# A change to a kernel

A Trainium2 kernel in Tile for eight cores. Each change is traced through the code before it is run; then its result is given, and at the end why.

## The inputs

From the reference program:

~~~python
kernel_name = 'mk_adj_preln_d1_adj_r2_b4b1c4'
_drawn_inputs = setup_float32
def setup_float32(seed: int=0):
    np.random.seed(seed)
    _w = jnp.asarray
    def _rec_inputs():
        import jax
        import jax.numpy as jnp
        _gk = jax.random.key(0)
        x = 7.22e-05 + 1 * jax.random.normal(jax.random.fold_in(_gk, 1), (8, 2048, 128), jnp.float32)
        _a = jax.random.bernoulli(jax.random.fold_in(_gk, 2), 0.00390625, (2048, 2048))
        _a = jnp.logical_or(_a, jnp.swapaxes(_a, -1, -2))
        _a = jnp.logical_or(_a, jnp.eye(2048, dtype=bool))
        _af = _a.astype(jnp.float32)
        _af = _af * jax.random.uniform(jax.random.fold_in(_gk, 3), (2048, 2048), jnp.float32, 0.05, 0.119748)
        adj = _af
        return (x, adj)
    x, adj = _rec_inputs()
    def _L0_gnn_setup():
        import jax, jax.numpy as jnp
        import numpy as np
        B, N, F_IN, F_OUT = (8, 2048, 128, 128)
        key = jax.random.key(0)
        k1, k2, k3 = jax.random.split(key, 3)
        H = jax.random.normal(k1, (B, N, F_IN), dtype=jnp.float32)
        W = jax.random.normal(k2, (F_IN, F_OUT), dtype=jnp.float32) * (1.0 / np.sqrt(F_IN))
        A = jax.random.normal(k3, (N, N), dtype=jnp.float32) * (1.414 * np.sqrt(2.0 / (N + N)))
        return {'H': H, 'W': W, 'A': A}
    _L0_gnn_all = _L0_gnn_setup()
    _L0_gnn_in = {k: v for k, v in _L0_gnn_all.items() if k in ('W',)}
    del _L0_gnn_all
    return {'x': x, 'adj': adj, 'L0_gnn_W': _L0_gnn_in['W']}
def setup_float32(seed=0):
    import zlib
    import numpy as np
    out = dict(_drawn_inputs(seed))
    spreads = {}
    factors = {}
    for name, (base, spread) in spreads.items():
        noise = np.random.default_rng([zlib.crc32(name.encode()), seed]).standard_normal(out[name].shape)
        drawn = base * np.exp(spread * noise) if base else spread * noise
        out[name] = jnp.asarray(drawn.astype(out[name].dtype))
    for name, factor in factors.items():
        out[name] = (out[name] * factor).astype(out[name].dtype)
    return out
def setup_inputs():
    return {k: jnp.asarray(v).astype(jnp.bfloat16) for k, v in setup_float32(0).items()}
~~~

## The kernel

This version passes the check below.

~~~python
from concourse import bass, mybir
from concourse.libnrt import (
    PhysicalAddress,
    get_dma_mask_from_physical,
    logical_to_physical_core_id,
)
from concourse.masks import make_identity
BF = mybir.dt.bfloat16
F32 = mybir.dt.float32
ALU = mybir.AluOpType
ACTF = mybir.ActivationFunctionType
ET = mybir.EngineType
P = 128
R = 8
F = 128
EPS = 1e-5
NG = 4
NT = 16
SEND = [(0, 1), (1, 1), (2, 2), (4, 1), (5, 1), (6, 1), (7, 1)]
COL_LOADS = [(0, 4), (4, 4), (8, 4), (12, 2), (14, 2)]
GROUPS = [(2 * i, 2) for i in range(7)] + [(14, 1), (15, 1)]
OUT_CHUNKS = [(b, 1) for b in range(8)]
O_SEM = list(range(8))
B_BANK = [4, 5, 6, 0, 1, 3, 4, 2, None]
MEAN_BANKS = [(0, 1), (2,), (1,), (3,)]
W_BANK = [3, 2, 2, 1]
T_BANK = [None, 4, 2, 0]
OUT_BANKS = [(4, 5), (6, 0), (3, 4), (5, 2), (6, 0), (1, 3), (4, 5), (2, 6)]
def input_shard_spec():
    return {"x": (None, ("core_a", "core_b", "hbm"), None)}
def kernel(tc, ins, outs):
    nc = tc.nc
    with (
        tc.tile_pool(name="const", bufs=1) as const,
        tc.tile_pool(name="sb", bufs=1) as sb,
        tc.tile_pool(name="work", bufs=2) as work,
        tc.tile_pool(name="ps", bufs=1, space=bass.MemoryType.PSUM) as ps,
        tc.manual_schedule(engines={ET.PE, ET.DVE, ET.Activation, ET.Pool, ET.SP}),
    ):
        body(tc, nc, ins, outs, const, sb, work, ps)
def body(tc, nc, ins, outs, const, sb, work, ps):
    x, adj, w = ins["x"], ins["adj"], ins["L0_gnn_W"]
    out = outs[0]
    gath = [
        sb.tile([P, 8, nb * 256], BF, name=f"gath{g}") for g, (_, nb) in enumerate(SEND)
    ]
    dall = sb.tile([P, 8, 2], F32, name="dall")
    recv = [
        sb.tile([P, R, nb * 256], BF, name=f"recv{k}")
        for k, (_, nb) in enumerate(OUT_CHUNKS)
    ]
    xs = [sb.tile([P, 2, 256], BF, name=f"xs{c}") for c in range(NG)]
    wt = const.tile([P, F], BF, name="wt")
    cs = [sb.tile([P, n, 256], BF, name=f"cs{k}") for k, (_, n) in enumerate(COL_LOADS)]
    rs = [sb.tile([P, 2048], BF, name=f"rs{j}") for j in range(2)]
    zero = const.tile([P, 512], BF, name="zero")
    ones = const.tile([P, 1], BF, name="ones")
    avg = const.tile([P, 1], BF, name="avg")
    epst = const.tile([P, 1], F32, name="epst")
    tiny = const.tile([P, 1], F32, name="tiny")
    ident = const.tile([P, P], BF, name="ident")
    center = const.tile([P, P], BF, name="center")
    mine = [sb.tile([P, 2, 2, F], BF, name=f"mine{c}") for c in range(NG)]
    def load_x(c, eng):
        eng.dma_start(
            out=xs[c][:],
            in_=x[2 * c : 2 * c + 2].rearrange("b (p j) f -> p b (j f)", j=2),
        )
    load_x(0, nc.scalar)
    load_x(1, nc.scalar)
    nc.scalar.dma_start(out=wt[:], in_=w[:, :])
    nc.scalar.preload_act_table(ACTF.Sqrt)
    nc.vector.memset(zero[:], 0.0)
    nc.vector.memset(ones[:], 1.0)
    nc.vector.memset(avg[:], 1.0 / F)
    nc.vector.memset(epst[:], EPS)
    nc.vector.memset(tiny[:], 2e-38)
    nk = len(OUT_CHUNKS)
    ns = len(SEND)
    cc_cm = tc.collective(
        replica_groups=[list(range(R))],
        shared_outs=[g[:] for g in gath] + [dall[:]] + [r[:] for r in recv],
        sems=ns + 1 + max(O_SEM) + 1 + 2,
    )
    with cc_cm as cc:
        sem_g = cc.sems[:ns]
        sem_d = cc.sems[ns]
        sem_o = [cc.sems[ns + 1 + i] for i in O_SEM]
        sem_sent, sem_far = cc.sems[-2:]
        make_identity(nc, ident[:])
        nc.vector.tensor_scalar(center[:], ident[:], -1.0 / F, None, ALU.add)
        pid = nc.sync.partition_id()
        arow = adj[bass.ds(pid * 256, 256), :].rearrange("(p j) m -> j p m", j=2)
        acol = adj[:, bass.ds(pid * 256, 256)].rearrange("(p t) n -> p t n", t=NT)
        for j in range(2):
            nc.sync.dma_start(out=rs[j][:], in_=arow[j])
        for k, (t0, n) in enumerate(COL_LOADS):
            nc.sync.dma_start(out=cs[k][:], in_=acol[:, t0 : t0 + n, :])
        load_x(2, nc.sync)
        load_x(3, nc.sync)
        bank = [ps.tile([P, 512], F32, name=f"bank{i}") for i in range(7)]
        small = ps.tile([P, 512], F32, name="small")
        pts, xTs, hTs, sqs, phs, pvs = [{} for _ in range(6)]
        def s1(c):
            xv = xs[c][:].rearrange("p b (j f) -> p (b j) f", j=2)
            pt = (bank[T_BANK[c]] if c else small)[:, 0:256]
            pt = pt.bitcast(BF).rearrange("p (t q) -> p t q", t=4)
            for t in range(4):
                nc.tensor.transpose(pt[:, t, :], xv[:, t, :], ident[:])
            pts[c] = pt
        def s1_out(c):
            xT = work.tile([P, 4, P], BF, name="xT")
            nc.vector.tensor_copy(xT[:], pts[c])
            xTs[c] = xT
        pcs = {}
        def s2_mm(c):
            pcs[c] = [
                bank[i][:].rearrange("p (t q) -> p t q", t=4) for i in MEAN_BANKS[c]
            ]
            for pc in pcs[c]:
                nc.tensor.matmul(pc, center[:], xTs[c][:], start=True, stop=True)
        def s2_relu(c, eng):
            hT = work.tile([P, 4, P], BF, name="hT")
            if eng is nc.scalar:
                nc.scalar.activation(hT[:], pcs[c][0], ACTF.Relu)
            else:
                nc.vector.tensor_scalar(hT[:], pcs[c][0], 0.0, None, ALU.max)
            hTs[c] = hT
        def s2_sq(c):
            sq = work.tile([P, 4, P], BF, name="sq")
            nc.scalar.activation(sq[:], pcs[c][-1], ACTF.Square)
            sqs[c] = sq
        def s3_var(c):
            pv = small[:, 4 + 4 * c : 8 + 4 * c]
            for t in range(4):
                nc.tensor.matmul(
                    pv[:, t : t + 1], sqs[c][:, t, :], avg[:], start=True, stop=True,
                    skip_group_check=True,
                )
        def s3_w(c):
            ph = bank[W_BANK[c]][:].rearrange("p (t f) -> p t f", t=4)
            for t in range(4):
                nc.tensor.matmul(ph[:, t, :], hTs[c][:, t, :], wt[:], start=True, stop=True)
            phs[c] = ph
        def s3_rstd(c):
            rstd = work.tile([P, 4, 1], F32, name="rstd")
            std = work.tile([P, 4], F32, name="std")
            nc.scalar.activation(
                std[:], small[:, 4 + 4 * c : 8 + 4 * c], ACTF.Sqrt, bias=epst[:]
            )
            nc.vector.reciprocal(rstd[:, :, 0], std[:])
            pvs[c] = rstd
        def s3_out(c, halves=1, eng=None):
            rstd = pvs[c]
            mv = mine[c][:].rearrange("p b j f -> p (b j) f")
            if eng is not None:
                for t in range(4):
                    eng.activation(mv[:, t], phs[c][:, t], ACTF.Copy, scale=rstd[:, t])
                return
            n = 4 // halves
            for i in range(halves):
                ts = slice(n * i, n * i + n)
                nc.vector.tensor_tensor(
                    mv[:, ts], phs[c][:, ts], rstd[:, ts].to_broadcast([P, n, F]), ALU.mult,
                )
        def bcast_g(g):
            b0, nb = SEND[g]
            c, o = b0 // 2, b0 % 2
            cc.remote_dma_broadcast_einops(
                gath[g][:], mine[c][:, o : o + nb].rearrange("p b j f -> p (b j f)"),
                remote_sem=sem_g[g], local_sem=sem_sent,
                repeat="R (a e) g -> S (R a) e g", sizes={"a": 16},
            )
            cc.wait_inc(sem_g[g], 16, acquire=[gath[g][:]])
        def warm(dst, n, cols=512):
            for _ in range(n):
                nc.tensor.matmul(
                    dst[:, :cols], zero[:, :P], zero[:, :cols], start=True, stop=True
                )
        bn = sb.tile([P, NT, 2, P], BF, name="bn")
        pbs = [None] * len(GROUPS)
        def b_rows(i, js=(0, 1)):
            t0, n = GROUPS[i]
            if js[0] == 0:
                b = small[:, 256:] if i == 8 else bank[B_BANK[i]][:, : 256 * n]
                pbs[i] = b.rearrange("p (u j q) -> p u j q", u=n, j=2)
            for jn in js:
                for u in range(n):
                    nc.tensor.matmul(
                        pbs[i][:, u, jn, :],
                        rs[jn][:].rearrange("q (p t) -> q t p", t=NT)[:, t0 + u, :],
                        ident[:], start=u == 0 and jn == 0, stop=False,
                        skip_group_check=True,
                    )
        def b_cols(i):
            t0, n = GROUPS[i]
            pb = pbs[i]
            for u in range(n):
                t = t0 + u
                k = max(j for j, (s0, _) in enumerate(COL_LOADS) if s0 <= t)
                nc.tensor.matmul(
                    pb[:, u, :, :], ident[:],
                    cs[k][:, t - COL_LOADS[k][0], :].rearrange("p (q j) -> p j q", j=2),
                    start=False, stop=True, skip_group_check=True,
                )
            if i % 2 == 0 and i < 8 or i == 8:
                nc.scalar.activation(bn[:, t0 : t0 + n], pb, ACTF.Relu)
            else:
                nc.vector.tensor_scalar(bn[:, t0 : t0 + n], pb, 0.0, None, ALU.max)
        pd = bank[6][:, 0:2]
        def degree(i):
            t0, n = GROUPS[i]
            for t in range(t0, t0 + n):
                for jn in range(2):
                    nc.tensor.matmul(
                        pd[:, jn : jn + 1], bn[:, t, jn, :], ones[:],
                        start=t == 0 and jn == 0, stop=t == NT - 1,
                        skip_group_check=True,
                    )
        warm(small, 4)
        s1(0)
        s1(1)
        s1_out(0)
        s1_out(1)
        warm(bank[1], 1, 256)
        s2_mm(0)
        s2_relu(0, nc.vector)
        s2_sq(0)
        s2_mm(1)
        s2_sq(1)
        for i in range(3):
            b_rows(i, (0,))
        s3_var(0)
        s3_w(0)
        s3_rstd(0)
        s2_relu(1, nc.scalar)
        b_rows(3, (0,))
        s3_out(0)
        bcast_g(0)
        b_rows(4, (0,))
        b_rows(8, (0,))
        s3_var(1)
        s3_rstd(1)
        for i in (0, 1, 2, 3, 4, 8):
            b_rows(i, (1,))
        s3_w(1)
        s3_out(1)
        b_cols(0)
        b_cols(1)
        b_rows(5)
        b_cols(2)
        b_cols(3)
        b_rows(7)
        b_rows(6)
        b_cols(4)
        for i in range(5, 9):
            b_cols(i)
        for i in range(9):
            degree(i)
        s1(2)
        dis = sb.tile([P, 2], F32, name="dis")
        ndis = sb.tile([P, 2], F32, name="ndis")
        dsq = sb.tile([P, 2], F32, name="dsq")
        nc.scalar.activation(dsq[:], pd, ACTF.Sqrt, bias=tiny[:])
        nc.vector.reciprocal(dis[:], dsq[:])
        cc.remote_dma_broadcast_einops(
            dall[:], dis[:], remote_sem=sem_d, local_sem=sem_sent,
            repeat="R (a e) j -> S (R a) e j", sizes={"a": 16},
        )
        cc.wait_inc(sem_d, 16, acquire=[dall[:]])
        bcast_g(1)
        bcast_g(2)
        s1_out(2)
        s1(3)
        s2_mm(2)
        bs = sb.tile([P, NT, 2, P], BF, name="bs")
        res = [
            sb.tile([P, nb, 2, F], BF, name=f"res{k}") for k, (_, nb) in enumerate(OUT_CHUNKS)
        ]
        def scale_b(ts):
            for t in ts:
                dsc = dall[:, t // 2, t % 2 : t % 2 + 1]
                if t in (1, 8, 13):
                    nc.scalar.activation(bs[:, t], bn[:, t], ACTF.Copy, scale=dsc)
                elif t in (5, 10):
                    nc.gpsimd.tensor_scalar(bs[:, t], bn[:, t], dsc, None, ALU.mult)
                else:
                    nc.vector.tensor_scalar(bs[:, t], bn[:, t], dsc, None, ALU.mult)
        scale_b((1,))
        s2_relu(2, nc.scalar)
        s2_sq(2)
        s1_out(3)
        s2_mm(3)
        nc.vector.tensor_scalar(ndis[:], dis[:], -1.0, None, ALU.mult)
        def chunk(k, hooks=None, mid=None, before_fold=None):
            b0, nb = OUT_CHUNKS[k]
            c, o = b0 // 2, b0 % 2
            g = max(i for i, (s0, _) in enumerate(SEND) if s0 <= b0)
            go = b0 - SEND[g][0]
            gv = gath[g][:].rearrange("p e (b j f) -> p e b j f", b=SEND[g][1], j=2)
            xv = xs[c][:].rearrange("p b (j f) -> p b j f", j=2)
            po = [bank[i][:, :F].rearrange("p (b f) -> p b f", b=nb) for i in OUT_BANKS[k]]
            tk = work.tile([P, nb, 2, F], F32, name=f"t{nb}")
            def mm(t, jn):
                nc.tensor.matmul(
                    po[jn], bs[:, t, jn, :], gv[:, t // 2, go : go + nb, t % 2, :],
                    start=t == 0, stop=t == NT - 1,
                )
            def fold(jn):
                nc.vector.scalar_tensor_tensor(
                    tk[:, :, jn, :], po[jn], ndis[:, jn : jn + 1],
                    mine[c][:, o : o + nb, jn, :], ALU.mult, ALU.add,
                )
            def finish(js):
                nc.vector.scalar_tensor_tensor(
                    res[k][:, :, js, :], tk[:, :, js, :], 0.0, xv[:, o : o + nb, js, :],
                    ALU.max, ALU.add,
                )
            if hooks is not None:
                for t in range(NT):
                    for jn in range(2):
                        mm(t, jn)
                    if t in hooks:
                        hooks[t]()
                before_fold()
                fold(0)
                fold(1)
                finish(slice(0, 2))
            else:
                for jn in range(2):
                    for t in range(NT):
                        mm(t, jn)
                    fold(jn)
                    finish(slice(jn, jn + 1))
                    if jn == 0 and mid is not None:
                        mid()
        def arms(engines):
            for arm in tc.SwitchCoreId(engines):
                rank = arm.logical % R
                base = arm.logical - rank
                phys = [
                    logical_to_physical_core_id(base + q, arm.node_id_4, trn_type="TRN2")
                    for q in range(R)
                ]
                masks = [get_dma_mask_from_physical(phys[q], phys[0]) for q in range(R)]
                yield rank, masks, PhysicalAddress.from_phys(phys[0])
        def send(k, rank, masks, dst, js=slice(0, 2)):
            cc.remote_dma_fused([
                bass.RemoteDMATransfer(
                    dma_engine_mask=masks[rank],
                    srcs=[res[k][:, 0, js, :]],
                    dsts=[bass.Dst(
                        recv[k][:, rank, :].rearrange("p (j f) -> p j f", j=2)[:, js, :],
                        rid=dst.rid, pnc=dst.pnc,
                        write_sem=(sem_far if k == nk - 1 and rank >= 4 else sem_o[k]).sem,
                    )],
                )
            ], local_sem=sem_sent)
        def hook():
            s3_var(2)
            s3_w(2)
            s3_rstd(2)
            s2_relu(3, nc.scalar)
            s2_sq(3)
        def mid1():
            s3_var(3)
            s3_w(3)
            s3_rstd(3)
            s3_out(3, 2)
        def send_early(near, far):
            for rank, masks, dst in arms([ET.Pool]):
                ks = near if rank < 4 else far
                if rank and ks:
                    for k in ks:
                        send(k, rank, masks, dst)
        scale_b([t for t in range(NT) if t != 1])
        chunk(0, {7: hook}, before_fold=lambda: (s3_out(2, 2), bcast_g(3), bcast_g(4)))
        chunk(1, mid=mid1)
        send_early((0, 1), (0,))
        bcast_g(5)
        chunk(2)
        send_early((2,), (1,))
        bcast_g(6)
        chunk(3)
        send_early((3,), (2, 3))
        for k in range(4, nk):
            chunk(k)
        for rank, masks, dst in arms([ET.Pool, ET.SP]):
            if rank == 0:
                near = sum(m.bit_count() for m in masks[1:4])
                far = sum(m.bit_count() for m in masks[4:])
                for k in range(nk):
                    ov = out[k].rearrange("(r p j) f -> p r (j f)", r=R, p=P)
                    nc.sync.dma_start(out=ov[:, 0], in_=res[k][:, 0].rearrange("p j f -> p (j f)"))
                    if k < nk - 1:
                        if O_SEM.index(O_SEM[k]) == k:
                            ks = [i for i in range(nk) if O_SEM[i] == O_SEM[k]]
                            cc.wait_inc(
                                sem_o[k], (near + far) * (len(ks) if k < 4 else 2), acquire=[recv[i][:] for i in ks]
                            )
                        nc.sync.dma_start(out=ov[:, 1:], in_=recv[k][:, 1:])
                    else:
                        cc.wait_inc(sem_o[k], 2 * near, acquire=[recv[k][:, 1:4]])
                        nc.sync.dma_start(out=ov[:, 1:4], in_=recv[k][:, 1:4])
                        cc.wait_inc(sem_far, 2 * far, acquire=[recv[k][:, 4:]])
                        nc.sync.dma_start(out=ov[:, 4:], in_=recv[k][:, 4:])
                cc.wait_inc(
                    sem_sent, (ns + 1) * nc.gpsimd.remote_dma_broadcast_local_sem_inc,
                    acquire_for_writing=[m[:] for m in mine] + [dis[:]], block_collective=True,
                )
            else:
                for k in range(4, nk):
                    for j in range(2):
                        send(k, rank, masks, dst, slice(j, j + 1))
                cc.wait_inc(
                    sem_sent,
                    (ns + 1) * nc.gpsimd.remote_dma_broadcast_local_sem_inc
                    + (4 + 2 * (nk - 4)) * masks[rank].bit_count(),
                    acquire_for_writing=[m[:] for m in mine] + [dis[:]] + [r[:] for r in res],
                    block_collective=True,
                )
~~~

## The check

Each version is built for the chip and then run in the instruction-level simulator with its race detector on. The run must end, and the outputs must be finite and agree with the reference within bounds. A version can fail by a data race, a semaphore race, a deadlock, NaN or inf, wrong values, a read of memory that it has not written, or a refusal by the build. The simulator fills memory that was never written with NaN and refuses most reads of bytes that still belong to an earlier tile. Tile gives a tile its slot at its first write; tiles of one tag take their slots in the order in which the code first writes them, while other ready work may be reordered; a deadlock over slots is found when the kernel is built.

## Change 1, to the kernel above

~~~diff
--- before.py
+++ after.py
@@ -61,6 +61,10 @@
     ident = const.tile([P, P], BF, name="ident")
     center = const.tile([P, P], BF, name="center")
     mine = [sb.tile([P, 2, 2, F], BF, name=f"mine{c}") for c in range(NG)]
+    x_last = sb.tile([P, 2, F], BF, name="x_last")
+    mine_last = sb.tile([P, 2, F], BF, name="mine_last")
+    ndis_last = sb.tile([P, 2], F32, name="ndis_last")
+    res_last = sb.tile([P, 2, F], BF, name="res_last")
     def load_x(c, eng):
         eng.dma_start(
             out=xs[c][:],
@@ -80,13 +84,13 @@
     cc_cm = tc.collective(
         replica_groups=[list(range(R))],
         shared_outs=[g[:] for g in gath] + [dall[:]] + [r[:] for r in recv],
-        sems=ns + 1 + max(O_SEM) + 1 + 2,
+        sems=ns + 1 + max(O_SEM) + 1 + 3,
     )
     with cc_cm as cc:
         sem_g = cc.sems[:ns]
         sem_d = cc.sems[ns]
         sem_o = [cc.sems[ns + 1 + i] for i in O_SEM]
-        sem_sent, sem_far = cc.sems[-2:]
+        sem_sent, sem_near, sem_far = cc.sems[-3:]
         make_identity(nc, ident[:])
         nc.vector.tensor_scalar(center[:], ident[:], -1.0 / F, None, ALU.add)
         pid = nc.sync.partition_id()
@@ -98,6 +102,11 @@
             nc.sync.dma_start(out=cs[k][:], in_=acol[:, t0 : t0 + n, :])
         load_x(2, nc.sync)
         load_x(3, nc.sync)
+        for i in range(2):
+            nc.sync.dma_start(
+                out=x_last[64 * i : 64 * i + 64],
+                in_=x[7].rearrange("(h q i) f -> i q h f", h=2, i=2)[i],
+            )
         bank = [ps.tile([P, 512], F32, name=f"bank{i}") for i in range(7)]
         small = ps.tile([P, 512], F32, name="small")
         pts, xTs, hTs, sqs, phs, pvs = [{} for _ in range(6)]
@@ -334,6 +343,30 @@
                     finish(slice(jn, jn + 1))
                     if jn == 0 and mid is not None:
                         mid()
+        def to_last_order(dst, src):
+            for h in range(2):
+                for i in range(2):
+                    nc.sync.dma_start(
+                        out=dst[64 * i : 64 * i + 64, h], in_=src[64 * h : 64 * h + 64, i]
+                    )
+        def last_chunk():
+            k = nk - 1
+            g = len(SEND) - 1
+            gv = gath[g][:].rearrange("p e (j f) -> p e j f", j=2)
+            tk = work.tile([P, 2, F], F32, name="t_last")
+            for h in range(2):
+                po = bank[OUT_BANKS[k][h]][:, :F]
+                for t in range(NT):
+                    nc.tensor.matmul(
+                        po, bs[:, t, :, 64 * h : 64 * h + 64], gv[:, t // 2, t % 2, :],
+                        start=t == 0, stop=t == NT - 1,
+                    )
+                nc.vector.scalar_tensor_tensor(
+                    tk[:, h], po, ndis_last[:, h : h + 1], mine_last[:, h], ALU.mult, ALU.add,
+                )
+                nc.vector.scalar_tensor_tensor(
+                    res_last[:, h], tk[:, h], 0.0, x_last[:, h], ALU.max, ALU.add,
+                )
         def arms(engines):
             for arm in tc.SwitchCoreId(engines):
                 rank = arm.logical % R
@@ -344,6 +377,21 @@
                 ]
                 masks = [get_dma_mask_from_physical(phys[q], phys[0]) for q in range(R)]
                 yield rank, masks, PhysicalAddress.from_phys(phys[0])
+        def send_last(h, rank, masks, dst):
+            bits = [b for b in range(16) if masks[rank] >> b & 1]
+            half = len(bits) // 2
+            sem = sem_o[nk - 1] if h == 0 else sem_far if rank >= 4 else sem_near
+            cc.remote_dma_fused([
+                bass.RemoteDMATransfer(
+                    dma_engine_mask=sum(1 << b for b in bits[half * i : half * i + half]),
+                    srcs=[res_last[64 * i : 64 * i + 64, h]],
+                    dsts=[bass.Dst(
+                        recv[nk - 1][64 * h : 64 * h + 64, rank, F * i : F * i + F],
+                        rid=dst.rid, pnc=dst.pnc, write_sem=sem.sem,
+                    )],
+                )
+                for i in range(2)
+            ], local_sem=sem_sent)
         def send(k, rank, masks, dst, js=slice(0, 2)):
             cc.remote_dma_fused([
                 bass.RemoteDMATransfer(
@@ -352,7 +400,7 @@
                     dsts=[bass.Dst(
                         recv[k][:, rank, :].rearrange("p (j f) -> p j f", j=2)[:, js, :],
                         rid=dst.rid, pnc=dst.pnc,
-                        write_sem=(sem_far if k == nk - 1 and rank >= 4 else sem_o[k]).sem,
+                        write_sem=sem_o[k].sem,
                     )],
                 )
             ], local_sem=sem_sent)
@@ -379,43 +427,57 @@
         send_early((0, 1), (0,))
         bcast_g(5)
         chunk(2)
+        to_last_order(ndis_last, ndis)
+        to_last_order(mine_last, mine[3][:, 1])
         send_early((2,), (1,))
         bcast_g(6)
         chunk(3)
         send_early((3,), (2, 3))
-        for k in range(4, nk):
+        for k in range(4, nk - 1):
             chunk(k)
-        for rank, masks, dst in arms([ET.Pool, ET.SP]):
+        last_chunk()
+        for rank, masks, dst in arms([ET.Pool, ET.SP, ET.Activation]):
             if rank == 0:
                 near = sum(m.bit_count() for m in masks[1:4])
                 far = sum(m.bit_count() for m in masks[4:])
-                for k in range(nk):
+                for k in range(nk - 1):
                     ov = out[k].rearrange("(r p j) f -> p r (j f)", r=R, p=P)
                     nc.sync.dma_start(out=ov[:, 0], in_=res[k][:, 0].rearrange("p j f -> p (j f)"))
-                    if k < nk - 1:
-                        if O_SEM.index(O_SEM[k]) == k:
-                            ks = [i for i in range(nk) if O_SEM[i] == O_SEM[k]]
-                            cc.wait_inc(
-                                sem_o[k], (near + far) * (len(ks) if k < 4 else 2), acquire=[recv[i][:] for i in ks]
-                            )
-                        nc.sync.dma_start(out=ov[:, 1:], in_=recv[k][:, 1:])
-                    else:
-                        cc.wait_inc(sem_o[k], 2 * near, acquire=[recv[k][:, 1:4]])
-                        nc.sync.dma_start(out=ov[:, 1:4], in_=recv[k][:, 1:4])
-                        cc.wait_inc(sem_far, 2 * far, acquire=[recv[k][:, 4:]])
-                        nc.sync.dma_start(out=ov[:, 4:], in_=recv[k][:, 4:])
+                    if O_SEM.index(O_SEM[k]) == k:
+                        ks = [i for i in range(nk) if O_SEM[i] == O_SEM[k]]
+                        cc.wait_inc(
+                            sem_o[k], (near + far) * (len(ks) if k < 4 else 2),
+                            acquire=[recv[i][:] for i in ks],
+                        )
+                    nc.sync.dma_start(out=ov[:, 1:], in_=recv[k][:, 1:])
+                k = nk - 1
+                ov = out[k].rearrange("(r h q j) f -> h q r (j f)", r=R, h=2, q=64)
+                own = out[k][0 : 2 * P].rearrange("(h q i) f -> h i q f", h=2, i=2)
+                for h in range(2):
+                    for i in range(2):
+                        nc.scalar.dma_start(out=own[h, i], in_=res_last[64 * i : 64 * i + 64, h])
+                rv = [recv[k][64 * h : 64 * h + 64] for h in range(2)]
+                cc.wait_inc(sem_o[k], near + far, acquire=[rv[0][:, 1:]])
+                nc.sync.dma_start(out=ov[0][:, 1:], in_=rv[0][:, 1:])
+                cc.wait_inc(sem_near, near, acquire=[rv[1][:, 1:4]])
+                nc.sync.dma_start(out=ov[1][:, 1:4], in_=rv[1][:, 1:4])
+                cc.wait_inc(sem_far, far, acquire=[rv[1][:, 4:]])
+                nc.sync.dma_start(out=ov[1][:, 4:], in_=rv[1][:, 4:])
                 cc.wait_inc(
                     sem_sent, (ns + 1) * nc.gpsimd.remote_dma_broadcast_local_sem_inc,
                     acquire_for_writing=[m[:] for m in mine] + [dis[:]], block_collective=True,
                 )
             else:
-                for k in range(4, nk):
+                for k in range(4, nk - 1):
                     for j in range(2):
                         send(k, rank, masks, dst, slice(j, j + 1))
+                for h in range(2):
+                    send_last(h, rank, masks, dst)
                 cc.wait_inc(
                     sem_sent,
                     (ns + 1) * nc.gpsimd.remote_dma_broadcast_local_sem_inc
                     + (4 + 2 * (nk - 4)) * masks[rank].bit_count(),
-                    acquire_for_writing=[m[:] for m in mine] + [dis[:]] + [r[:] for r in res],
+                    acquire_for_writing=[m[:] for m in mine] + [dis[:]] + [r[:] for r in res]
+                    + [res_last[:]],
                     block_collective=True,
                 )
~~~

### Trace

1. The diff, in order.
 - New `sb` tiles `x_last`, `mine_last`, `ndis_last` and `res_last`.
 - One more collective semaphore, with `sem_near` inserted.
 - Two SP loads into `x_last`.
 - `to_last_order` makes four SP copies per call.
 - `last_chunk` replaces `chunk(7)` on banks 2 and 6, with work tag `t_last`.
 - `send_last` sends in halves `h`, with two transfers per call.
 - `send` loses its `sem_far` case.
 - The final arms gain Activation; waits and output DMAs for k = 7 are rewritten, and the drain list gains `res_last`.

2. Semaphore indices. ns = 7 and `max(O_SEM) + 1` = 8, so 7 + 1 + 8 + 3 = 19 semaphores. `sem_g` is 0..6, `sem_d` is 7, `sem_o` is 8..15, and `cc.sems[-3:]` is 16..18. No index is shared.

3. Row order. A core's local row is 2p + j. With p = 64h + q and j = i it is 128h + 2q + i, which is what `"(h q i) f"` spells with q = 64. The load writes `x_last[64i + q, h, :]` from that row: source `[64, 2, 128]`, destination `[64, 2, 128]`. i = 0 fills partitions 0-63 and i = 1 fills 64-127, so every byte is written before `last_chunk` reads it. The local shard has 256 rows, since `input_shard_spec` splits dim 1 over eight cores.

4. `to_last_order`. For h = 0, i = 1 it writes `dst[64:128, 0]` from `src[0:64, 1]`; for h = 1, i = 0 it writes `dst[0:64, 1]` from `src[64:128, 0]`. All four quadrants are covered, with the same map as step 3. For `ndis` each side is 64 partitions of one fp32; for `mine[3][:, 1]` it is `[64, 128]` bf16. Batch 7 has c = 3, o = 1, so the source is right. Partitions move along dim 0 only, which is the form the Trainium skill's DMA page requires. A partition-only access pattern for `ndis_last[..., h]` is new here; whether the builder wants an explicit last dim is not printed.

5. Is the source ready? `ndis` is written by `nc.vector.tensor_scalar(ndis[:], ...)` before `chunk(0)`. `mine[3]` is written by `s3_out(3, 2)` in `mid1`, inside `chunk(1)`. The copies follow `chunk(2)` in program order, and they are ordinary tile accesses, so their waits are generated. Could SP holding on them close a cycle? The producers are DVE work needing PE and earlier gathers, and the broadcasts those gathers need precede the copies in the code. Nothing printed there reads what these SP copies write except `last_chunk`, which is later.

6. `last_chunk` operands. The stationary operand is `bs[:, t, :, 64h : 64h + 64]`, shape `[128, 2, 64]`, that is 128 columns in order (i, q). Output partition 64i + q therefore holds node p = 64h + q, j = i, matching `x_last`, `mine_last` and `ndis_last[:, h]`. The moving operand `gv[:, t // 2, t % 2, :]` is `[128, 128]` from `gath[6]`, whose width is 256, so `(j f)` gives j = 2. t = 0 reads e 0, j 0; t = 7 reads e 3, j 1; t = 15 reads e 7, j 1. `start` falls at 0 and `stop` at 15.
 The two-dim stationary pattern steps 128 and then 1 element inside the partition, which the Trainium skill's SBUF page allows for an operand's later dims. The passing code has multi-dim moving operands and a stepped stationary one (`rs` through `"q (p t) -> q t p"`), but no two-dim stationary one, so a stricter shape check in the builder remains an open doubt.

7. PSUM. h = 0 uses bank 2, h = 1 bank 6. Chunks 4, 5 and 6 use (6, 0), (1, 3) and (4, 5). Bank 2's previous user is chunk 3's jn = 1, bank 6's is chunk 4's jn = 0; the folds that read them are tracked on the same tiles. Each group opens with its own `start` in a bank with no other open group. In the fold only `po` comes from PSUM; the other operands are SBUF tiles starting at partition 0, so there is neither a second PSUM input nor a quadrant mismatch. The finish has two SBUF inputs, both at partition 0.

8. Tags and space. `t_last` has one allocation of 1 KiB with two slots; the new `sb` tiles add about 1.5 KiB. Large tiles are 32 KiB gathers, 32 KiB receives and 8 KiB each for `cs`, `rs`, `bn` and `bs`, well under the limit.

9. `send_last` data. The source `res_last[64i : 64i + 64, h]` goes to `recv[7][64h : 64h + 64, rank, 128i : 128i + 128]`, both `[64, 128]`. The columns are (j f) with j = i, so receiver partition 64h + q holds rows of node p. All four (h, i) pairs fill the slot, without overlap.

10. `send_last` counts. Let m be the mask's bit count. Two transfers of m // 2 bits each give m increments per h when m is even. Then h = 0 gives `sem_o[7]` a total of near + far, h = 1 gives `sem_near` near from ranks 1..3 and `sem_far` far from 4..7, exactly the three waits. Each wait asks for its semaphore's full total, so no other subset of increments can meet it.
 With odd m one bit would be dropped and the wait would starve. `get_dma_mask_from_physical` is not printed, so m is unknown; the split into two halves presumes an even count.

11. Local drain. Early sends: 4 per rank, near (0, 1), (2), (3), far (0), (1), (2, 3). Then k = 4, 5, 6 twice gives 6, and `send_last` gives 2, total 12. The constant is 4 + 2 * 4 = 12 times m. It agrees.

12. `send` without its far case. It is now called for k <= 6 only, where the old condition was false. For k = 4..6 the wait is 2 * (near + far), met by two sends per rank.

13. Rank 0's output. `ov[0][:, 1:]` is `[64, 7, 256]`, equal to `rv[0][:, 1:]`. `ov[1]` is split 1:4 and 4:, each behind its own wait with the matching acquire. `own[h, i]` takes 64 rows 128h + 2q + i from `res_last[64i.., h]`. The four own writes and three others cover `out[7]` once, with no overlapping bytes. ACT issues the own writes and is now in the arm's engine list.

14. `res[7]` is never written now, yet the drain lists `r[:] for r in res`. Is that a read of unwritten bytes? It stands in `acquire_for_writing`, which by its name claims the tile for writing; no instruction reads `res[7]`, since rank 0's loop stops at `nk - 1` and `send` never gets k = 7. How that call treats a slotless tile is not printed.

15. Weighing. No count, index or shape contradicts another. Open points are m's parity, the partition-only pattern for `ndis_last[..., h]`, the two-dim stationary pattern and the unwritten `res[7]` in the drain, none shown to fail. The riskiest new access is the receive of h = 1, closed by `cc.wait_inc(sem_near, near, ...)` and `cc.wait_inc(sem_far, far, ...)`. The forecast is a pass.

Verdict before the run: it passes the check (chance of passing: 66 in 100).

### Result

The version was refused by the build.

~~~text
AssertionError: matmul: the stationary operand (lhsT) lowers to [[4096, 128], [128, 2], [1, 64]], which must be a [K, M] pattern with exactly one free dimension (got 3 dims including the partition dim); slice or rearrange lhsT so its free dims merge (the compiler back end: "RHS AP can only have one free dimension")
~~~

## Trying a fix

The message's `[[4096, 128], [128, 2], [1, 64]]` is `bs[:, t, :, 64 * h : 64 * h + 64]` in `last_chunk`: one `bs` row holds 16 * 2 * 128 = 4096 elements, `j` steps 128, and only 64 adjacent columns are taken. The two free dims cannot merge, which the matmul requires; step 6 of the trace left exactly this as a doubt. The passing `bs[:, t, jn, :]` and the stepped `rs` slice each have one free dim. A repair can supply the 128 columns (j, q) of each half with a single step. Reordering `bs` itself as (h, j, q) would split the column run of chunks 0 to 6, and interleaving j would change every `_last` row order. A second tile in half-major order leaves both users intact. No other stationary operand has this shape.

~~~diff
--- before.py
+++ after.py
@@ -284,4 +284,5 @@
         s2_mm(2)
         bs = sb.tile([P, NT, 2, P], BF, name="bs")
+        bs_last = sb.tile([P, 2, 2 * NT, 64], BF, name="bs_last")
         res = [
             sb.tile([P, nb, 2, F], BF, name=f"res{k}") for k, (_, nb) in enumerate(OUT_CHUNKS)
@@ -359,5 +360,6 @@
                 for t in range(NT):
                     nc.tensor.matmul(
-                        po, bs[:, t, :, 64 * h : 64 * h + 64], gv[:, t // 2, t % 2, :],
+                        po, bs_last[:, h, 2 * t : 2 * t + 2, :].rearrange("p j q -> p (j q)"),
+                        gv[:, t // 2, t % 2, :],
                         start=t == 0, stop=t == NT - 1,
                     )
@@ -428,4 +430,10 @@
         bcast_g(5)
         chunk(2)
+        for h in range(2):
+            nc.scalar.activation(
+                bs_last[:, h],
+                bs[:].rearrange("p t j q -> p (t j) q")[:, :, 64 * h : 64 * h + 64],
+                ACTF.Copy,
+            )
         to_last_order(ndis_last, ndis)
         to_last_order(mine_last, mine[3][:, 1])
~~~

Each `bs_last` slice is 128 adjacent elements in the order (j, q), so it merges to one free dim, and output partition 64i + q keeps its meaning. Two ACT copies of finished `bs` fill every byte before `last_chunk`; the tile adds 8 KiB per partition, which fits. The copies are bf16 to bf16. The remaining risks are faults the refusal hid: an odd mask count in `send_last`, how its two transfers count, and the unwritten `res[7]` in the drain. Chance of passing: 72 in 100.

The patched version was refused by the build.

~~~text

~~~

### A second try, on top of the first

The stationary-operand message is gone, so the first cause seems right and a second refusal shows, likely one that it hid. The tool prints no text for it, so no name or number ties it to a line. The likeliest line is the one that step 14 left open. `res` still makes eight tiles, but `last_chunk` writes `res_last`, so `res[7]` has no write. Tile gives a slot at the first write, yet the drain lists `r[:] for r in res`, which names the slotless tile. The change set this off by replacing `chunk(7)`. A repair can keep `res` to the seven tiles that `chunk`, `send` and rank 0 use. Step 4 left another doubt: `dst[..., h]` on `ndis_last` has only its partition dim. Slices of width one give both copies an explicit free dim.

~~~diff
--- before.py
+++ after.py
@@ -286,5 +286,6 @@
         bs_last = sb.tile([P, 2, 2 * NT, 64], BF, name="bs_last")
         res = [
-            sb.tile([P, nb, 2, F], BF, name=f"res{k}") for k, (_, nb) in enumerate(OUT_CHUNKS)
+            sb.tile([P, nb, 2, F], BF, name=f"res{k}")
+            for k, (_, nb) in enumerate(OUT_CHUNKS[:-1])
         ]
         def scale_b(ts):
@@ -349,5 +350,6 @@
                 for i in range(2):
                     nc.sync.dma_start(
-                        out=dst[64 * i : 64 * i + 64, h], in_=src[64 * h : 64 * h + 64, i]
+                        out=dst[64 * i : 64 * i + 64, h : h + 1],
+                        in_=src[64 * h : 64 * h + 64, i : i + 1],
                     )
         def last_chunk():
~~~

Every remaining `res` tile is written by `chunk` for k = 0 to 6, and the drain then names only tiles that have a slot. The copies move the same bytes with shapes [64, 1] and [64, 1, 128]. No count changes, and 512 bytes per partition come free. The empty message leaves the cause unproven: the paired masks in `send_last`, or the added copies, could be the refused line instead, which holds the chance near even. Chance of passing: 50 in 100.

The patched version passed the check.

The pass confirms the single-step stationary operand and, with it, the pair of hunks in the last try; the patched version was not run on a chip. It cures the refusals for the check. The second message is empty, so the cause of that refusal is a guess. It gives up no part of the change and adds two ScalarE copies and an 8 KiB tile per partition.

## Why change 1 failed

The deciding rule, which the first message states, is that a matmul's stationary operand must lower to one free dim; the SBUF rule on later dims does not give it. Before the change every such operand was one run of 128 columns, adjacent or evenly stepped.

A second refusal then showed. The runs fit a rule that a tile named in a drain needs a write, since that gives it its slot. `chunk(7)` supplied that write before the change. The empty message does not prove this, and the width-one slices entered in the same run. They are the less likely cure: `to_last_order` is called before `last_chunk`, whose matmul raised the first message, so its calls had probably been accepted already.

On a chip. The build refuses this version, so no program exists and nothing reaches a chip.

The trace in hindsight. Step 6 found the first spot. It gave the steps 128 and 1 and noted that the passing code has no such stationary operand. It let the operand through on the SBUF rule that later dims step inside the partition, which says where elements are addressed, not how many free dims lhsT may have. Step 15 then called the receive of h = 1 the riskiest new access and forecast a pass.

Every stationary operand in the passing code has one free dim, among them `sqs[c][:, t, :]` and `bn[:, t, jn, :]`. The `cs` view, whose two free dims (j at step 1, q at step 2) do not merge, is a moving one. That contrast marked the risk, though the limit itself is not printed before the message.

Step 14 saw that `res[7]` is never written and reasoned that no instruction reads it. The better question was whether a tile without a slot may stand in the drain at all. The version with only the operand mended was refused again, and the patched version, which no longer makes that tile, passed. That makes step 14 the likely place of the second fault, not a proven one.

To carry over. When a change slices a matmul's stationary operand across two free dims, check that they merge into one: the outer step must equal the inner count times the inner step, here 128 against 64. When it also moves the only write of a tile elsewhere, look at every list that still names the tile, and check whether a tile without a write may stand there.
